# A change to a kernel

A Trainium2 kernel in Tile for eight cores. Each change is traced through the code before it is run; then its result is given, and at the end why.

## The inputs

From the reference program:

~~~python
kernel_name = 'mk_perceiver_d1_seqx_r4_216559'
~~~

The reference program's inputs, by name, type and shape, before any split over the cores:

~~~text
x: bfloat16 [1, 256, 512]
ctx_512: bfloat16 [1, 4096, 128]
L0_xattn_Wq: bfloat16 [2048, 512]
L0_xattn_w_kc_q: bfloat16 [16, 128, 384]
L0_xattn_w_kc_kv: bfloat16 [16, 128, 128]
L0_xattn_W_qr: bfloat16 [16, 384, 64]
L0_xattn_W_kr: bfloat16 [16, 128, 64]
L0_xattn_Wo: bfloat16 [512, 2048]
L0_attn_ln_w: bfloat16 [512]
L0_attn_ln_b: bfloat16 [512]
L0_attn_W_in: bfloat16 [512, 1536]
L0_attn_W_out: bfloat16 [512, 512]
L0_ffn_w1: bfloat16 [1408, 512]
L0_ffn_w2: bfloat16 [512, 1408]
L0_ffn_w3: bfloat16 [1408, 512]
~~~

## The kernel

This version passes the check below. Parts that the changes do not touch are left out, as marked.

~~~python
from contextlib import ExitStack
import numpy as np
import ml_dtypes
from concourse import mybir
import concourse.bass as bass
from concourse.mybir import AluOpType as A, ActivationFunctionType as AF, AxisListType as AX, EngineType as ET
BF = mybir.dt.bfloat16
F32 = mybir.dt.float32
F16 = mybir.dt.float16
G8 = [list(range(8))]
ALLAX = ("core_a", "core_b", "hbm")
EPS = 1e-5
SYNC = mybir.DependencyInfo(mybir.DependencyClass.Sync, mybir.DependencyReason.DATA)
def input_shard_spec():
    return {
        "ctx_512": (None, ALLAX, None),
        "L0_xattn_Wq": (ALLAX, None),
        "L0_xattn_w_kc_q": (ALLAX, None, None),
        "L0_xattn_w_kc_kv": (ALLAX, None, None),
        "L0_xattn_W_qr": (ALLAX, None, None),
        "L0_xattn_W_kr": (ALLAX, None, None),
        "L0_xattn_Wo": (None, ALLAX),
# ... lines 23 to 26 left out
def _tables():
# ... lines 28 to 49 left out
    C = np.ones((256, 2, 4, 32))
    C[..., :16] = np.cos(ang)[:, None, None, :]
    S = np.zeros((256, 2, 4, 16))
    sg = np.sin(ang) * np.tile([-1.0, 1.0], 8)[None, :]
# ... lines 54 to 63 left out
def _consts():
    bf = ml_dtypes.bfloat16
    sel = np.zeros((128, 2, 4, 32), np.float32)
    for r in range(8):
        for a in range(16):
            for qt in range(2):
                sel[16 * r + a, qt, :, 2 * a + qt] = 1.0
    i32 = np.tile(np.eye(32, dtype=np.float32), (4, 4))
    bones = np.kron(np.eye(4, dtype=np.float32), np.ones((32, 32), np.float32))
    return np.concatenate([sel.reshape(128, 256), i32, bones], axis=1).astype(bf)
def kernel(tc, ins, outs):
    nc = tc.nc
    V, S, P, T = nc.vector, nc.scalar, nc.gpsimd, nc.tensor
# ... lines 77 to 95 left out
    out = outs[0]
    def mm(o, l, r, start=True, stop=True):
        return T.matmul(o, lhsT=l, rhs=r, start=start, stop=stop)
    with ExitStack() as stack, tc.sbuf_pool(name="sb", bufs=1) as sb, tc.sbuf_pool(name="wk", bufs=1) as wk, tc.manual_schedule():
        xt = sb.tile([128, 2, 512], BF, name="xt")
        kv = sb.tile([128, 4, 128], BF, name="kv")
        kvt = sb.tile([128, 2, 4, 128], BF, name="kvt")
        cst = sb.tile([128, 512], BF, name="cst")
        wqn = sb.tile([128, 2, 512], BF, name="wqn")
        wkr = sb.tile([128, 2, 64], BF, name="wkr")
        wkcq_t = sb.tile([128, 2, 384], BF, name="wkcq_t")
        qtab = sb.tile([128, 3, 2, 256], BF, name="qtab")
        wqr = sb.tile([128, 3, 2, 64], BF, name="wqr")
        wkv_t = sb.tile([128, 2, 128], BF, name="wkv_t")
        wo_t = sb.tile([128, 4, 256], BF, name="wo_t")
        xr4 = sb.tile([128, 512], BF, name="xr4")
        rtab = sb.tile([128, 384], F32, name="rtab")
        win = sb.tile([128, 4, 1536], BF, name="win")
        wout = sb.tile([128, 4, 512], BF, name="wout")
        lr = sb.tile([128, 2, 4], BF, name="lr")
        w1n = sb.tile([88, 2, 512], BF, name="w1n")
        w3n = sb.tile([88, 2, 512], BF, name="w3n")
        w2n = sb.tile([128, 4, 176], BF, name="w2n")
# ... lines 119 to 132 left out
        idt = sb.tile([128, 128], BF, name="idt")
        ident = idt[:]
        V.memset(ident, 0.0)
        P.affine_select(out=ident, in_=ident, compare_op=A.not_equal, fill=1.0, base=0, pattern=[[-1, 128]], channel_multiplier=1)
        sel4 = cst[:, 0:256].rearrange("p (q c t) -> p q (c t)", q=2, c=4)
        i32x4 = cst[:, 256:384]
        bones = cst[:, 384:512]
        c512 = sb.tile([128, 1], BF, name="c512")
        V.memset(c512[:], 1.0 / 512.0)
        wmf = sb.tile([128, 2], F32, name="wmf")
        wmb = sb.tile([128, 2], BF, name="wmb")
        warm = sb.tile([128, 512], BF, name="warm")
        V.memset(warm[:], 0.0)
        onef = sb.tile([128, 128], F32, name="onef")
        V.memset(onef[:], 1.0)
        mhalf = sb.tile([128, 2], F32, name="mhalf")
        V.memset(mhalf[:], -0.5)
        c1536 = sb.tile([128, 1], F32, name="c1536")
        V.memset(c1536[:], 1536.0)
        n1536 = sb.tile([128, 32], F16, name="n1536")
        V.memset(n1536[:], -1536.0)
        m192 = sb.tile([128, 1], F32, name="m192")
        V.memset(m192[:], -192.0)
        wst = sb.tile([128, 4], F32, name="wst")
        V.memset(wst[:], 0.0)
        kvr = sb.tile([128, 4, 130], BF, name="kvr")
        V.memset(kvr[:, :, 128:130], 1.0)
        par = [sb.tile([128, 514], BF, name=f"par{q}") for q in range(2)]
        V.memset(par[0][:, 513:514], 0.0)
        P4 = sb.tile([128, 128], F32, name="P4")
        kvTa = sb.tile([128, 256], BF, name="kvTa")
        kvTb = sb.tile([128, 256], BF, name="kvTb")
        KV = [sb.tile([128, 8, 260], BF, name=f"KV{i}") for i in range(2)]
        KT = [sb.tile([128, 8, 256], BF, name=f"KT{i}") for i in range(2)]
        hT = sb.tile([128, 4, 258], BF, name="hT")
        V.memset(hT[:, :, 256:258], 1.0)
        nones = sb.tile([128, 128], BF, name="nones")
        V.memset(nones[:], -1.0 / 512.0)
        wqT = sb.tile([128, 4, 2, 128], BF, name="wqT")
        qkT = sb.tile([128, 2, 256], BF, name="qkT")
        W2 = sb.tile([128, 3, 2, 64], BF, name="W2")
        wkrT = sb.tile([128, 128], BF, name="wkrT")
        qT = sb.tile([128, 2, 256], BF, name="qT")
        RS = sb.tile([128, 256], F32, name="RS")
        D2 = sb.tile([128, 2, 128], F32, name="D2")
        qr = sb.tile([128, 256], BF, name="qr")
        M = sb.tile([128, 2, 512], BF, name="M")
        Mm = sb.tile([128, 2], BF, name="Mm")
        Q1 = sb.tile([128, 8, 4, 176], F16, name="Q1")
        Q3 = sb.tile([128, 8, 4, 176], F16, name="Q3")
        Q2 = sb.tile([128, 11, 512], F16, name="Q2")
        sn1 = sb.tile([128, 704], F16, name="sn1")
        sn3 = sb.tile([128, 704], F16, name="sn3")
        sA = sb.tile([128, 512], F16, name="sA")
        sB = sb.tile([48, 512], F16, name="sB")
        swb = sb.tile([128, 3], F32, name="swb")
        wp = sb.tile([128, 4, 1536], BF, name="wp")
        wop = sb.tile([128, 4, 4, 130], BF, name="wop")
        bwr = sb.tile([128, 384], F32, name="bwr")
        lwT = sb.tile([128, 8], F32, name="lwT")
        brep = sb.tile([128, 4, 32], BF, name="brep")
        xcL = sb.tile([128, 128], F32, name="xcL")
        xcN = sb.tile([32, 512], BF, name="xcN")
        mux = sb.tile([128, 2], F32, name="mux")
        ctxN = sb.tile([128, 4, 128], BF, name="ctxN")
        ctxT = sb.tile([128, 4, 128], BF, name="ctxT")
        rden = sb.tile([128, 2, 2], F32, name="rden")
        recv = [sb.tile([128, 514], BF, name=f"recv{q}") for q in range(2)]
        wsr = sb.tile([128, 8, 4], F32, name="wsr")
        KTR = sb.tile([128, 8, 128], BF, name="KTR")
        VR = sb.tile([128, 8, 128], BF, name="VR")
        fr = [sb.tile([32, 8, 256], BF, name=f"fr{w}") for w in range(2)]
# ... lines 205 to 208 left out
        def send(k, dst, src, **kw):
            incs[k] = incs.get(k, 0) + cc.remote_dma_broadcast_einops(dst, src, remote_sem=cc.sems[k], **kw)
        def wait(k, *t, block=False):
            cc.wait_inc(cc.sems[k], incs[k], acquire=list(t), block_collective=block)
        px_ = stack.enter_context(tc.psum_pool(name="px", bufs=1))
        def X(shape, dt, nm):
            return px_.tile(shape, dt, name=nm, tag="X", bufs=2)
        def OA(shape, dt, nm):
            return px_.tile(shape, dt, name=nm, tag="OA", bufs=1)
        def OB(shape, dt, nm):
            return px_.tile(shape, dt, name=nm, tag="OB", bufs=1)
        def dummy(scr, n, cols=256):
            for _ in range(n):
                mm(scr[:, 0:cols], warm[:, 0:128], warm[:, 0:cols])
        with tc.psum_pool(name="ps", bufs=1) as ps:
            def SS(nm):
                return ps.tile([128, 2, 512], F32, name=nm, tag="S", bufs=2)
            def SB(nm):
                return ps.tile([128, 2, 1024], BF, name=nm, tag="S", bufs=2)
            scr = OA([128, 512], F32, "scr")
            dummy(scr, 5, 512)
            st = wk.tile([128, 2, 6], F32, name="st")
            mv = wk.tile([128, 2, 2], F32, name="mv")
            jx = wk.tile([128, 2], BF, name="jx")
            vv = wk.tile([128, 2], F32, name="vv")
            rs = wk.tile([128, 2], F32, name="rs")
# ... lines 235 to 248 left out
            t1 = wk.tile([128, 4, 128], BF, name="t1")
            t2 = wk.tile([128, 4, 128], BF, name="t2")
# ... lines 251 to 266 left out
            nmu = wk.tile([128, 256], F32, name="nmu")
# ... lines 268 to 280 left out
            def qb_mm(c, pb):
                pbs[c] = pb
                for h in range(2):
                    mm(pb[:, 0, h * 256:(h + 1) * 256], wkcq_t[:, h, c * 128:(c + 1) * 128], qkT[:, h, :])
            def qb_ev(c):
                pb = pbs[c]
                qb = wk.tile([128, 2, 256], BF, name="qb", bufs=3)
                S.copy(qb[:].rearrange("p h q -> p (h q)"), pb[:, 0, :])
                qc = wk.tile([128, 2, 2, 256], BF, name="qc", bufs=3)
                qcs.append(qc)
                for v in range(2):
                    def rot(eng):
                        return eng.tensor_tensor(qc[:, v], qb[:], qtab[:, c, v:v + 1, :].broadcast_to([128, 2, 256]), A.mult)
# ... lines 294 to 302 left out
            def pool_qc():
                qb, qc = late["qc01"]
                P.tensor_tensor(qc[:, 1], qb[:], qtab[:, 0, 1:2, :].broadcast_to([128, 2, 256]), A.mult)
            qb_mm(0, SS("pb0"))
            qb_mm(1, SS("pb1"))
# ... lines 308 to 330 left out
            pqr = [SS("pqr0"), SS("pqr1")]
            dummy(pqr[1][:, 1, :], 3)
            for c, v in [(0, 0), (1, 0), (1, 1), (2, 0), (0, 1), (2, 1)]:
                for q in range(2):
                    for h in range(2):
                        mm(pqr[q][64 * h:64 * h + 64, 0, 0:128], (wqr, W2)[v][:, c, h, :], qcs[c][:, v, h, 128 * q:128 * q + 128], start=(c == 0 and v == 0), stop=(c == 2 and v == 1))
            jw = wk.tile([128, 1024], BF, name="qo", bufs=2)
            S.activation(jw[0:88, :], w1n[:].rearrange("p i d -> p (i d)"), AF.Abs, accum_out=wst[0:88, 0:1])
            pqt = [[OB([128, 256], F32, "pqt00"), X([128, 256], F32, "pqt01")], [X([128, 256], F32, "pqt10"), OA([128, 256], F32, "pqt11")]]
            dummy(pqt[1][1], 1)
            for q in range(2):
                V.tensor_tensor(qr[:, 128 * q:128 * q + 128], pqr[q][:, 0, 0:128], RS[:, 128 * q:128 * q + 128], A.mult)
# ... lines 343 to 348 left out
            def later(out_, in_):
                i = nc.sync.dma_start(out=out_, in_=in_)
                tc.add_manual_dep(i.ins, anchor.ins.name, SYNC, reason="after kv")
                return i
# ... lines 353 to 362 left out
            later(rtab[:], d_rtab[bass.ds(pid, 1), :, :].rearrange("o p f -> (o p) f"))
            po = [OA([128, 2, 256], F32, "poA"), OB([128, 2, 256], F32, "poB")]
            def scores(g):
                t, r = g // 8, g % 8
                pp = wk.tile([128, 2, 512], BF, name="pp", bufs=4)
# ... lines 368 to 384 left out
            def av(g, pp):
                t, r = g // 8, g % 8
                for l in range(2):
                    for q in range(2):
                        for h in range(2):
                            mm(po[h][:, q, 0:129], pp[:, l, (2 * h + q) * 128:(2 * h + q + 1) * 128],
                               KV[t][:, r, l * 130:l * 130 + 129], start=(g == 0 and l == 0 and q == 0), stop=(g == 15 and l == 1 and q == 1))
            isw = wk.tile([128, 3], F32, name="isw")
            def wsum_a():
                V.tensor_reduce(wst[0:88, 1:2], w3n[:].rearrange("p i d -> p (i d)"), AX.X, A.add, apply_absolute_value=True)
                V.tensor_reduce(wst[:, 2:3], w2n[:].rearrange("p j c -> p (j c)"), AX.X, A.add, apply_absolute_value=True)
                send(3, wsr[:], wst[:], repeat="R p f -> S p R f")
                wait(3, wsr[:])
            def wsum_b():
                wsum = late["ws"]
                pwx = X([128, 3], F32, "pwx")
                mm(pwx[:], onef[:], wsum[:])
                V.tensor_scalar(swb[:], pwx[:], 1.0 / (1408.0 * 512.0), EPS, A.mult, A.max)
                V.reciprocal(isw[:], swb[:])
            def M_m():
                pwm = X([128, 2], F32, "pwm")
                for h in range(2):
                    for j in range(4):
                        mm(pwm[:, h:h + 1], wo_t[:, j, h * 128:(h + 1) * 128], c512[:], start=(j == 0), stop=(j == 3))
                V.tensor_copy(wmf[:], pwm[:])
                V.tensor_copy(wmb[:], wmf[:])
            def M_a(h):
                pw_ = X([128, 512], BF, "pw_")
                for j in range(4):
                    T.transpose(pw_[:, j * 128:(j + 1) * 128], wo_t[:, j, h * 128:(h + 1) * 128], ident)
                woT = wk.tile([128, 512], BF, name="woT", bufs=2)
                V.tensor_scalar(woT[:], pw_[:], wmf[:, h:h + 1], None, A.subtract)
                late["woT", h] = woT
            def M_b(h):
                pm = X([128, 512], F32, "pm")
                mm(pm[:], wkv_t[:, h, :], late["woT", h][:])
                V.tensor_copy(M[:, h, :], pm[:])
            def M_c():
                pmm = X([128, 2], F32, "pmm")
                for h in range(2):
                    mm(pmm[:, h:h + 1], wkv_t[:, h, :], wmb[:, h:h + 1])
                V.tensor_copy(Mm[:], pmm[:])
            def quant(wn, k, np_):
                n = wn.shape[1] * wn.shape[2]
                wf = wn[:].rearrange("p i d -> p (i d)")
                qo = wk.tile([128, 1024], BF, name="qo", bufs=2)
                V.tensor_scalar(qo[0:np_, 0:n], wf, isw[0:np_, k:k + 1], 192.0, A.mult, A.add)
                V.tensor_scalar(qo[0:np_, 0:n], qo[0:np_, 0:n], 191.0, 193.0, A.max, A.min)
                late["qo", k] = qo
            def q13(k, sn, Qd, sem):
                qo = late["qo", k]
                px = X([128, 4, 176], BF, "px")
                for i in range(2):
                    for b in range(4):
                        T.transpose(px[:, b, 88 * i:88 * i + 88], qo[0:88, i * 512 + b:(i + 1) * 512:4], ident[0:88, 0:88])
                V.tensor_scalar(sn[:], px[:].rearrange("p c f -> p (c f)"), 192.0, None, A.subtract)
                send(sem, Qd[:].rearrange("p r b f -> p r (b f)"), sn[:], repeat="R p f -> S p R f")
            def w2t():
                qo = late["qo", 2]
                px = late["px2"] = SB("px2")
                for j in range(4):
                    T.transpose(px[:, 0, j * 128:(j + 1) * 128], qo[:, j * 176:j * 176 + 128], ident)
                for j in range(4):
                    T.transpose(px[0:48, 1, j * 128:(j + 1) * 128], qo[:, j * 176 + 128:j * 176 + 176], ident)
            def w2t_evac():
                px = late["px2"]
                S.activation(sA[:], px[:, 0, 0:512], AF.Identity, bias=m192[:])
                S.activation(sB[:], px[0:48, 1, 0:512], AF.Identity, bias=m192[0:48, :])
            def rope(src, c0, dst, ns, rr=None, bias=None, o=None, mid=None):
                o = c0 if o is None else o
                n = 128 * ns
                ka = wk.tile([128, 256], F32, name="ka", bufs=2)
                kb = wk.tile([128, 8, 8, 2], F32, name="kb", bufs=2)
# ... lines 458 to 466 left out
                if rr is None:
                    dv = dst.rearrange("p (s f) -> p s f", s=4 * ns)
                    P.tensor_tensor(dv[:, :, 0:16], kav[:, :, 0:16], kb[:, 0:4 * ns].rearrange("p s i w -> p s (i w)"), A.add)
                    P.tensor_copy(dv[:, :, 16:32], kav[:, :, 16:32])
                else:
                    V.tensor_tensor(kav[:, :, 0:16], kav[:, :, 0:16], kb[:, 0:4 * ns].rearrange("p s i w -> p s (i w)"), A.add)
                    V.scalar_tensor_tensor(dst, ka[:, 0:n], rr, bias, A.mult, A.add)
            def win_a():
                V.tensor_copy(lwT[:].rearrange("p (s b) -> p s b", s=2), lr[:])
                V.tensor_copy(brep[:], lr[:, 1, :].unsqueeze(2).broadcast_to([128, 4, 32]))
            def win_b():
                pbw = X([128, 384], F32, "pbw")
                for b in range(4):
                    for g in range(4):
                        mm(pbw[32 * g:32 * g + 32, :].rearrange("p (s h f) -> p s h f", s=3, h=4), brep[:, b, :],
                           win[:, b, :].rearrange("p (s h g f) -> p s h g f", s=3, h=4, g=4)[:, :, :, g, :], start=(b == 0), stop=(b == 3))
                bws = wk.tile([128, 384], F32, name="bws")
                V.tensor_copy(bws[:], pbw[:])
                rope(bws, 0, bwr[:, 0:256], 2)
                P.tensor_copy(bwr[:, 256:384], bws[:, 256:384])
            def win_c(b):
                V.tensor_scalar(wp[:, b, :], win[:, b, :], lwT[:, b:b + 1], None, A.mult)
            def side_x():
                st2 = wk.tile([128, 6], F32, name="st2")
                V.bn_stats(st2[:], xr4[:])
                V.bn_aggr(mux[:], st2[:])
                for c in range(4):
                    sl = slice(32 * c, 32 * c + 32)
                    V.tensor_scalar(xcL[sl, :], xr4[sl, c * 128:(c + 1) * 128], mux[sl, 0:1], None, A.subtract)
                V.tensor_scalar(xcN[:], xr4[0:32, :], mux[0:32, 0:1], None, A.subtract)
            def side_wout():
                sm = wk.tile([128, 4], F32, name="sm_")
                jk = wk.tile([128, 1024], BF, name="qa", bufs=1)
                for b in range(4):
                    V.tensor_scalar(jk[:, (b % 2) * 512:(b % 2) * 512 + 512], wout[:, b, :], 0.0, 0.0, A.add, A.add, accum_out=sm[:, b:b + 1])
                nmw = wk.tile([128, 4], F32, name="nmw")
                V.tensor_scalar(nmw[:], sm[:], 1.0 / 512.0, None, A.mult)
                V.tensor_copy(wop[:, :, :, 128], nmw[:].unsqueeze(2).broadcast_to([128, 4, 4]))
                for b in range(4):
                    P.tensor_scalar(wop[:, b, :, 0:128], wout[:, b, :].rearrange("p (c f) -> p c f", c=4), nmw[:, b:b + 1], None, A.subtract)
            def wsum_r():
                wsum = wk.tile([128, 3], F32, name="wsum")
                V.tensor_reduce(wsum[:], wsr[:, :, 0:3].rearrange("p r f -> p f r"), AX.X, A.add)
                late["ws"] = wsum
            sides = {0: [wsum_a], 2: [side_x, lambda: P.tensor_copy(P4[:], i32x4)], 3: [wsum_r, M_m],
                     4: [wsum_b, lambda: quant(w1n, 0, 88), lambda: M_a(0)], 5: [lambda: M_a(1), lambda: quant(w3n, 1, 88)],
                     6: [lambda: q13(0, sn1, Q1, 4), lambda: M_b(0)], 7: [lambda: M_b(1), side_wout], 8: [lambda: q13(1, sn3, Q3, 4), M_c],
                     9: [win_a] + [lambda b=b: win_c(b) for b in range(4)],
                     10: [lambda: quant(w2n, 2, 128)]}
            pps = [scores(0), scores(1), scores(2)]
            dummy(po[0][:].rearrange("p q f -> p (q f)"), 2)
            for g in range(16):
                if 2 < g + 2 < 16:
# ... lines 520 to 523 left out
            def project(po, pM, first, sems):
# ... lines 525 to 529 left out
                for qt in range(2):
                    S.activation(ctxN[:, 2 * qt, :], po[0][:, qt, 0:128], AF.Copy, scale=rden[:, qt, 0:1])
                    V.tensor_scalar(ctxN[:, 2 * qt + 1, :], po[1][:, qt, 0:128], rden[:, qt, 1:2], None, A.mult)
                    pct[qt] = X([128, 256], BF, "pct")
# ... lines 534 to 539 left out
                if first:
                    rcl = wk.tile([128, 4], F32, name="rcl")
                    req = wk.tile([128, 4], BF, name="req")
                    rqs = wk.tile([128, 1], BF, name="rqs")
                    rdv = rden[:].rearrange("p q h -> p (q h)")
                    V.tensor_scalar(rcl[:], rdv, 1e-28, 1e24, A.max, A.min)
                    V.scalar_tensor_tensor(req[:], rcl[:], 1.0, rdv, A.mult, A.is_equal, accum_out=rqs[:])
                pms = [pM(qt) for qt in range(2)]
                if first:
                    dummy(pms[0][0][1], 2)
                for qt in range(2):
                    main, ext = pms[qt]
# ... lines 552 to 556 left out
                    if first and qt:
                        mm(ext[:, 1:2], KV[0][:, 0, 128:129].broadcast_to([128, 128]), rqs[:])
                    V.tensor_copy(par[qt][:, 512:513], ext[:, 0:1])
                    V.tensor_copy(par[qt][:, 0:256], main[0])
# ... lines 561 to 569 left out
            def rescale(po):
                mxp = wk.tile([128, 4, 8], F32, name="mxp")
                nmx = wk.tile([128, 4], F32, name="nmx")
                for h in range(2):
                    for qt in range(2):
                        k = 2 * h + qt
                        for t in range(2):
                            for r in range(0, 8, 2):
                                sm = X([128, 512], F32, "sm")
                                mm(sm[:], qT[:, h, qt * 128:qt * 128 + 128], KT[t][:, r:r + 2, :])
                                V.tensor_reduce(mxp[:, k, 4 * t + r // 2:4 * t + r // 2 + 1], sm[:], AX.X, A.max)
                        V.tensor_reduce(nmx[:, k:k + 1], mxp[:, k, :], AX.X, A.max, negate=True)
                for h in range(2):
                    for qt in range(2):
                        k = 2 * h + qt
                        for t in range(2):
                            for r in range(8):
                                sm = X([128, 256], F32, "sm")
                                mm(sm[:], qT[:, h, qt * 128:qt * 128 + 128], KT[t][:, r, :])
                                pn = wk.tile([128, 256], BF, name="pn", bufs=2)
# ... lines 590 to 593 left out
                                ptq = wk.tile([128, 256], BF, name="ptq", bufs=2)
# ... lines 595 to 598 left out
            def pM_s(qt):
                if qt:
                    t_, u_ = OB([128, 258], F32, "pMb"), SS("pMd")
                else:
                    u_, t_ = SS("pMc"), OA([128, 258], F32, "pMa")
                return (t_[:, 0:256], u_[:, 0, 0:256]), t_[:, 256:258]
            project(po, pM_s, True, (5, 6))
            win_b()
            R1 = OB([128, 512], F32, "R1")
            mm(R1[:], i32x4[0:32, :], xcN[:], start=True, stop=False)
        with tc.psum_pool(name="pt", bufs=1, reuse_waits="tile") as pt:
            def B(tag, shape, dt, nm):
                return pt.tile(shape, dt, name=nm, tag=tag, bufs=1)
            def LT(nm):
                return X([128, 130], F32, nm)
            fli = sb.tile([1, 1], mybir.dt.int32, name="fli")
            def tail(first, R1):
                scr = B("D", [128, 512], F32, "scr2")
                L1 = LT("L1")
                def L1_mm(qt):
                    for c in range(4):
                        mm(L1[32 * c:32 * c + 32, 0:128], sel4[:, qt, 0:32], recv[qt][:, c * 128:(c + 1) * 128], start=False, stop=False)
                mm(R1[:], sel4[:, 0, :], recv[0][:, 0:512], start=False, stop=False)
                mm(L1[:, 128:129], sel4[:, 0, :], recv[0][:, 512:513], start=True, stop=False)
                L1_mm(0)
                L1_mm(1)
                mm(L1[:, 129:130], KV[0][:, 0, 128:129].broadcast_to([128, 128]), recv[1][:, 513:514], start=False, stop=False)
                mm(L1[:, 128:129], sel4[:, 1, :], recv[1][:, 512:513], start=False, stop=True)
                mm(R1[:], sel4[:, 1, :], recv[1][:, 0:512], start=False, stop=True)
                Yb = wk.tile([128, 128], BF, name="Yb")
                V.tensor_tensor(Yb[:].rearrange("p (b f) -> p f b", b=4), L1[:, 0:128].rearrange("p (f b) -> p f b", b=4), xcL[:].rearrange("p (f b) -> p f b", b=4), A.add)
                YT = wk.tile([128, 4, 32], BF, name="YT")
                V.transpose(YT[:].rearrange("p b t -> p (b t)"), Yb[:])
                L1s = wk.tile([128, 130], F32, name="L1s")
                jq = wk.tile([128, 512], BF, name="jq")
                ss1 = wk.tile([128, 1], F32, name="ss1")
                S.activation(jq[:], R1[:], AF.Square, accum_out=ss1[:])
                S.copy(L1s[:], L1[:])
                v2 = wk.tile([128, 2], F32, name="v2")
                rr = sb.tile([128, 2], F32, name="rr")
# ... lines 639 to 645 left out
                kf2 = wk.tile([128, 128], BF, name="kf2")
                def rr0():
                    V.tensor_scalar(v2[:, 0:1], ss1[:], (1.0 + EPS) / 512.0, EPS * EPS, A.mult, A.add)
                    P.tensor_tensor(rr[:, 0:1], v2[:, 0:1], mhalf[:, 0:1], A.pow)
                rope(pK, 128, kf2[:], 1, rr[:, 0:1], bwr[:, 128:256], 0, mid=rr0)
                KTs = sb.tile([128, 128], BF, name="KTs")
                V.transpose(KTs[:], kf2[:])
                Vs = sb.tile([128, 128], BF, name="Vs")
                Vf = wk.tile([128, 128], F32, name="Vf")
                S.activation(Vf[:], pVQ[:, 1, :], AF.Copy, scale=rr[:, 0:1])
                send(7 if first else 12, KTR[:], KTs[:], repeat="R p f -> S p R f")
                P.tensor_tensor(Vs[:], Vf[:], bwr[:, 256:384], A.add)
                send(8 if first else 12, VR[:], Vs[:], repeat="R (u a) f -> S (R a) u f", sizes={"a": 16})
                qf = wk.tile([128, 128], BF, name="qf")
                rope(pVQ[:, 0, :], 0, qf[:], 1, rr[:, 0:1], bwr[:, 0:128], 0)
                qTs = wk.tile([128, 128], BF, name="qTs")
# ... lines 662 to 670 left out
                if first:
                    wait(4, Q1[:], Q3[:])
                    wait(14, Q2[:])
                xrc = sb.tile([128, 129], F32, name="xrc")
                xrh = sb.tile([128, 129], BF, name="xrh")
                xrl = sb.tile([128, 129], BF, name="xrl")
                rx1 = wk.tile([128, 1], F32, name="rx1")
                x1c = wk.tile([128, 128], F32, name="x1c")
                P.tensor_tensor(x1c[:], L1s[:, 0:128], xcL[:], A.add)
                P.tensor_tensor(xrc[:, 128:129], L1s[:, 128:129], mux[:, 0:1], A.add)
                V.tensor_scalar(v2[:, 1:2], ss1[:], 1.0 / 512.0, EPS, A.mult, A.add)
                P.tensor_tensor(rr[:, 1:2], v2[:, 1:2], mhalf[:, 0:1], A.pow)
                if first:
                    P.tensor_copy(fli[:], L1s[0:1, 129:130])
                P.tensor_scalar(rx1[:], rr[:, 1:2], 1.0, None, A.add)
                P.tensor_scalar(xrc[:, 0:128], x1c[:], rx1[:], None, A.mult)
                P.tensor_copy(xrh[:], xrc[:])
                P.tensor_tensor(xrl[:], xrc[:], xrh[:], A.subtract)
                dummy(scr, 10)
                nm = wk.tile([128, 4], F32, name="nm")
                den = wk.tile([128, 4], F32, name="den")
                Pn = wk.tile([128, 4, 256], BF, name="Pn")
                pS = [B("B", [128, 256], F32, "pS0"), B("C", [128, 256], F32, "pS1"), OB([128, 256], F32, "pS2"), OA([128, 256], F32, "pS3")]
                for hh in range(4):
                    for g in range(4):
                        sl = slice(32 * g, 32 * g + 32)
                        mm(pS[hh][sl, :].rearrange("p (r t) -> p r t", r=8), qTs[sl, 32 * hh:32 * hh + 32], KTR[sl, :, 32 * hh:32 * hh + 32])
                for hh in range(4):
                    V.tensor_reduce(nm[:, hh:hh + 1], pS[hh][:], AX.X, A.max, negate=True)
                    S.activation(Pn[:, hh, :].rearrange("p (i r a) -> p r i a", i=2, r=8), pS[hh][:].rearrange("p (r i a) -> p r i a", r=8, i=2), AF.Exp, bias=nm[:, hh:hh + 1], accum_out=den[:, hh:hh + 1])
                js = wk.tile([128, 2], BF, name="js")
                S.activation(js[:], warm[:, 0:2], AF.Silu)
                RW = ((0, 384), (384, 512))
                R2 = [B("A", [128, 384], F32, "R2a"), B("D", [128, 128], F32, "R2b")]
                def r2_init(lh, pieces):
                    for w, c, a, b in pieces:
                        for ch in range(4):
                            mm(R2[w][32 * ch:32 * ch + 32, c * 128 + a - RW[w][0]:c * 128 + b - RW[w][0]], ident[:, 32 * c:32 * c + 32], (xrh, xrl)[lh][:, a:b],
                               start=(lh == 0 and c * 128 + a == RW[w][0]), stop=False)
                RP = [(0, 0, 0, 128), (0, 1, 0, 128), (0, 2, 0, 128), (1, 3, 0, 128)]
                UU = ((0, 6), (6, 11))
                def ffn1(pz, Qz, w, off, bs=range(4)):
                    u0, u1 = UU[w]
                    for b in bs:
                        for g in range(4):
                            mm(pz[32 * g:32 * g + 32, :].rearrange("p (u s a) -> p u s a", u=u1 - u0, s=2), n1536[:] if off else xqT[:, b, :],
                               Qz[:, 2 * g:2 * g + 2, b, 16 * u0:16 * u1].rearrange("p s (u a) -> p u s a", a=16), start=(off and b == 0), stop=(not off and b == 3))
                PTs = wk.tile([128, 4, 2, 128], BF, name="PTs")
                rd = wk.tile([128, 4], F32, name="rd")
                Dq = wk.tile([128, 4, 32], BF, name="Dq")
                RDs = wk.tile([128, 128], F32, name="RDs")
                pP = [X([128, 2, 2, 128], BF, "pP0"), B("B", [128, 2, 2, 128], BF, "pP1")]
                dummy(R2[1], 5, 128)
                for hh in range(4):
                    for i in range(2):
                        T.transpose(pP[hh % 2][:, hh // 2, i, :], Pn[:, hh, i * 128:(i + 1) * 128], ident)
                    if hh == 2:
                        pB = [OB([128, 192], F32, "pB0")]
                        ffn1(pB[0], Q3, 0, True, (0, 1))
                    (lambda: dummy(R2[1], 3, 128), lambda: dummy(R2[1], 3, 128), lambda: r2_init(0, RP[:2]), lambda: r2_init(0, RP[2:]))[hh]()
                    if hh == 3:
                        L2 = LT("L2")
                        mm(L2[:, 0:129], ident, xrh[:], start=True, stop=False)
                        mm(L2[:, 0:129], ident, xrl[:], start=False, stop=False)
                        V.reciprocal(rd[:], den[:])
                        V.tensor_tensor(Dq[:], i32x4[:, 0:32].unsqueeze(1).broadcast_to([128, 4, 32]), rd[:].unsqueeze(2).broadcast_to([128, 4, 32]), A.mult)
                        pRD = LT("pRD")
                        mm(pRD[:, 0:128], bones, Dq[:].rearrange("p h q -> p (h q)"))
                    V.tensor_copy(PTs[:, hh], pP[hh % 2][:, hh // 2])
                pC = B("C", [128, 128], F32, "pC")
                for hh in range(4):
                    for i in range(2):
                        for g in range(4):
                            mm(pC[32 * g:32 * g + 32, 32 * hh:32 * hh + 32], VR[:, 2 * g + i, 32 * hh:32 * hh + 32], PTs[:, hh, i, 32 * g:32 * g + 32], start=(i == 0), stop=(i == 1))
                V.tensor_copy(RDs[:], pRD[:, 0:128])
                r2_init(1, RP)
                ffn1(pB[0], Q3, 0, True, (2, 3))
                pA = [OA([128, 192], F32, "pA0"), B("B", [128, 160], F32, "pA1")]
                c2T = wk.tile([128, 4, 32], BF, name="c2T")
                V.tensor_tensor(c2T[:].rearrange("p h q -> p (h q)"), pC[:], RDs[:], A.mult)
                for w in range(2):
                    for hh in range(4):
                        for c in range(4):
                            mm(R2[w][32 * c:32 * c + 32, :].rearrange("p (c f) -> p c f", f=128), c2T[:, hh, :], wop[:, hh, 3 * w:3 * w + 3 - 2 * w, 0:128], start=False, stop=(hh == 3))
                for hh in range(4):
                    for c in range(4):
                        mm(L2[32 * c:32 * c + 32, 0:129], c2T[:, hh, :], wop[:, hh, c, 0:129], start=False, stop=(hh == 3))
                pB.append(B("A", [128, 160], F32, "pB1"))
                ffn1(pA[0], Q1, 0, True)
                ffn1(pA[1], Q1, 1, True)
                amx = wk.tile([128, 2], F32, name="amx")
                ss2 = wk.tile([128, 2], F32, name="ss2")
                jq2 = wk.tile([128, 512], BF, name="jq2")
                V.tensor_reduce(amx[:, 0:1], R2[0][:], AX.X, A.max, apply_absolute_value=True)
                P.tensor_scalar(amx[:, 0:1], amx[:, 0:1], EPS * EPS ** 0.5, None, A.max)
                S.activation(jq2[:, 0:384], R2[0][:], AF.Square, accum_out=ss2[:, 0:1])
                x2c = wk.tile([128, 128], F32, name="x2c")
                S.copy(x2c[:], L2[:, 0:128])
                vse = wk.tile([128, 1], F32, name="vse")
                P.tensor_scalar(vse[:], ss2[:, 0:1], 1.0 / 512.0, EPS, A.mult, A.add)
                V.tensor_reduce(amx[:, 1:2], R2[1][:], AX.X, A.max, apply_absolute_value=True)
                S.activation(jq2[:, 384:512], R2[1][:], AF.Square, accum_out=ss2[:, 1:2])
                ffn1(pB[1], Q3, 1, True)
                vs2 = wk.tile([128, 1], F32, name="vs2")
                P.tensor_scalar(vs2[:], ss2[:, 1:2], 1.0 / 512.0, vse[:], A.mult, A.add)
                am_ = wk.tile([128, 1], F32, name="am_")
                V.tensor_scalar(am_[:], amx[:, 0:1], amx[:, 1:2], 1.0 / 127.0, A.max, A.mult)
                rc = wk.tile([128, 1], F32, name="rc")
                V.reciprocal(rc[:], am_[:])
                xq = wk.tile([128, 128], F16, name="xq")
                V.tensor_scalar(xq[:].rearrange("p (b f) -> p f b", b=4), x2c[:].rearrange("p (f b) -> p f b", b=4), rc[:], 1536.0, A.mult, A.add)
                xqT = wk.tile([128, 4, 32], F16, name="xqT")
                V.transpose(xqT[:].rearrange("p b t -> p (b t)"), xq[:])
                rs2 = wk.tile([128, 1], F32, name="rs2")
                P.tensor_tensor(rs2[:], vs2[:], mhalf[:, 0:1], A.pow)
                for pz, Qz, w in ((pA[0], Q1, 0), (pB[0], Q3, 0), (pA[1], Q1, 1), (pB[1], Q3, 1)):
                    ffn1(pz, Qz, w, False)
                am1 = wk.tile([128, 1], F32, name="am1")
                V.tensor_scalar(am1[:], am_[:], rs2[:], EPS / 127.0, A.mult, A.max)
                hsa = wk.tile([128, 1], F32, name="hsa")
                V.tensor_tensor(hsa[:], swb[:, 0:1], am1[:], A.mult)
                x2f = wk.tile([128, 128], F32, name="x2f")
                sb_ = wk.tile([128, 1], F32, name="sb_")
                V.tensor_tensor(sb_[:], swb[:, 1:2], am1[:], A.mult)
                mu2 = wk.tile([128, 1], F32, name="mu2")
                V.tensor_copy(mu2[:], L2[:, 128:129])
                ik = wk.tile([128, 1], F32, name="ik")
                V.reciprocal(ik[:], sb_[:])
                ek = wk.tile([128, 1], F32, name="ek")
                P.tensor_scalar(ek[:], ik[:], EPS / 127.0, None, A.mult)
                kw = wk.tile([128, 1], F32, name="kw")
                P.tensor_tensor(kw[:], sb_[:], swb[:, 2:3], A.mult)
                th = wk.tile([128, 352], F32, name="th")
                ub = wk.tile([128, 352], F32, name="ub")
                ah = wk.tile([128, 2], F32, name="ah")
                SL = [slice(32 * u0, 32 * u1) for u0, u1 in UU]
                for w in range(2):
                    S.activation(th[:, SL[w]], pA[w][:], AF.Silu, scale=hsa[:])
                S.activation(x2f[:], x2c[:], AF.Identity, bias=mu2[:])
                for w in range(2):
                    V.tensor_tensor(ub[:, SL[w]], th[:, SL[w]], pB[w][:], A.mult)
                    V.tensor_reduce(ah[:, w:w + 1], ub[:, SL[w]], AX.X, A.max, apply_absolute_value=True)
                ah4 = wk.tile([128, 2, 4], F32, name="ah4")
                V.tensor_tensor(ah4[:], ah[:].unsqueeze(2).broadcast_to([128, 2, 4]),
                                bones.rearrange("p (g t) -> p g t", g=4)[:, :, 0].unsqueeze(1).broadcast_to([128, 2, 4]), A.mult)
                pmx = X([128, 8], F32, "pmx")
                scr = B("D", [128, 512], F32, "scr4")
                pO = B("C", [128, 128], F32, "pO")
                def ffn2(u, off):
                    for c in range(4):
                        mm(pO[32 * c:32 * c + 32, 0:128], n1536[:] if off else hqT[:, u, :], Q2[:, u, c * 128:(c + 1) * 128],
                           start=(off and u == 0), stop=(not off and u == 10))
                for u in range(11):
                    ffn2(u, True)
                dummy(scr, 4)
                mm(pmx[:], P4[:], ah4[:].rearrange("p w g -> p (w g)"))
                j8 = wk.tile([128, 8], F32, name="j8")
                km = wk.tile([128, 1], F32, name="km")
                V.tensor_scalar(j8[:], pmx[:], 1.0 / 127.0, ek[:], A.mult, A.max, accum_out=km[:])
                s2 = wk.tile([128, 1], F32, name="s2")
                V.reciprocal(s2[:], km[:])
                hqT = wk.tile([128, 11, 32], F16, name="hqT")
                sh = wk.tile([128, 1], F32, name="sh")
                P.tensor_tensor(sh[:], km[:], kw[:], A.mult)
                dummy(scr, 5)
                hq = wk.tile([128, 352], F16, name="hq")
                V.tensor_scalar(hq[:, 0:224], ub[:, 0:224], s2[:], 1536.0, A.mult, A.add)
                S.activation(hq[:, 224:352], ub[:, 224:352], AF.Identity, bias=c1536[:], scale=s2[:])
                for u0, u1 in ((0, 7), (7, 11)):
                    sl = slice(32 * u0, 32 * u1)
                    V.transpose(hqT[:, u0:u1, :].rearrange("p u t -> p (u t)"), hq[:, sl])
                    for u in range(u0, u1):
                        ffn2(u, False)
                fo = sb.tile([128, 128], BF, name="fo")
                V.scalar_tensor_tensor(fo[:], pO[:, 0:128], sh[:], x2f[:], A.mult, A.add)
                for w in range(2):
                    send(9 + w if first else 13, fr[w][:].rearrange("t r (c f) -> t r c f", c=2), fo[64 * w:64 * w + 64, :], repeat="R (c t) f -> S t R c f", sizes={"c": 2})
            def store(w):
                (nc.sync, S)[w].dma_start(out=out[0].rearrange("(r t) f -> t r f", r=8)[:, :, 256 * w:256 * w + 256], in_=fr[w][:])
            tail(True, R1)
            unsafe = nc.values_load(fli[:], min_val=0, max_val=128)
            with tc.If(unsafe > 0) as cmp:
                for w in range(2):
                    wait(9 + w, fr[w][:], block=True)
                po = [OA([128, 2, 256], F32, "poA"), OB([128, 2, 256], F32, "poB")]
                rescale(po)
                project(po, lambda qt: ((B("A", [128, 256], F32, "pM")[:], B("B", [128, 256], F32, "pM_")[:]), X([128, 4], F32, "pmn")), False, (11, 11))
                R1 = OB([128, 512], F32, "R1")
                mm(R1[:], i32x4[0:32, :], xcN[:], start=True, stop=False)
                tail(False, R1)
                wait(13, fr[0][:], fr[1][:])
                for w in range(2):
# ... lines 863 to 868 left out
~~~

## The check

Each version is built for the chip and then run in the instruction-level simulator with its race detector on. The run must end, and the outputs must be finite and agree with the reference within bounds. A version can fail by a data race, a semaphore race, a deadlock, NaN or inf, wrong values, a read of memory that it has not written, or a refusal by the build. The simulator fills memory that was never written with NaN and refuses most reads of bytes that still belong to an earlier tile. Tile gives a tile its slot at its first write; tiles of one tag take their slots in the order in which the code first writes them, while other ready work may be reordered; a deadlock over slots is found when the kernel is built.

## Change 1, to the kernel above

~~~diff
--- before.py
+++ after.py
@@ -700,14 +700,15 @@
                     S.activation(Pn[:, hh, :].rearrange("p (i r a) -> p r i a", i=2, r=8), pS[hh][:].rearrange("p (r i a) -> p r i a", r=8, i=2), AF.Exp, bias=nm[:, hh:hh + 1], accum_out=den[:, hh:hh + 1])
                 js = wk.tile([128, 2], BF, name="js")
                 S.activation(js[:], warm[:, 0:2], AF.Silu)
-                RW = ((0, 384), (384, 512))
-                R2 = [B("A", [128, 384], F32, "R2a"), B("D", [128, 128], F32, "R2b")]
+                RW = ((0, 256), (256, 512))
+                R2 = [B("A", [128, 257], F32, "R2a"), B("D", [128, 256], F32, "R2b")]
+                V.memset(R2[0][:, 256:257], EPS * EPS ** 0.5)
                 def r2_init(lh, pieces):
                     for w, c, a, b in pieces:
                         for ch in range(4):
                             mm(R2[w][32 * ch:32 * ch + 32, c * 128 + a - RW[w][0]:c * 128 + b - RW[w][0]], ident[:, 32 * c:32 * c + 32], (xrh, xrl)[lh][:, a:b],
                                start=(lh == 0 and c * 128 + a == RW[w][0]), stop=False)
-                RP = [(0, 0, 0, 128), (0, 1, 0, 128), (0, 2, 0, 128), (1, 3, 0, 128)]
+                RP = [(0, 0, 0, 128), (0, 1, 0, 128), (1, 2, 0, 128), (1, 3, 0, 128)]
                 UU = ((0, 6), (6, 11))
                 def ffn1(pz, Qz, w, off, bs=range(4)):
                     u0, u1 = UU[w]
@@ -724,18 +725,22 @@
                 for hh in range(4):
                     for i in range(2):
                         T.transpose(pP[hh % 2][:, hh // 2, i, :], Pn[:, hh, i * 128:(i + 1) * 128], ident)
+                    if hh < 2:
+                        dummy(R2[1], 3, 128)
                     if hh == 2:
-                        pB = [OB([128, 192], F32, "pB0")]
-                        ffn1(pB[0], Q3, 0, True, (0, 1))
-                    (lambda: dummy(R2[1], 3, 128), lambda: dummy(R2[1], 3, 128), lambda: r2_init(0, RP[:2]), lambda: r2_init(0, RP[2:]))[hh]()
-                    if hh == 3:
                         L2 = LT("L2")
                         mm(L2[:, 0:129], ident, xrh[:], start=True, stop=False)
                         mm(L2[:, 0:129], ident, xrl[:], start=False, stop=False)
+                        dummy(R2[1], 2, 128)
+                    if hh == 3:
+                        r2_init(0, RP)
                         V.reciprocal(rd[:], den[:])
                         V.tensor_tensor(Dq[:], i32x4[:, 0:32].unsqueeze(1).broadcast_to([128, 4, 32]), rd[:].unsqueeze(2).broadcast_to([128, 4, 32]), A.mult)
                         pRD = LT("pRD")
-                        mm(pRD[:, 0:128], bones, Dq[:].rearrange("p h q -> p (h q)"))
+                        for g in range(4):
+                            mm(pRD[32 * g:32 * g + 32, 0:128], bones[:, 32 * g:32 * g + 32], Dq[:].rearrange("p h q -> p (h q)"))
+                        pB = [OB([128, 192], F32, "pB0")]
+                        ffn1(pB[0], Q3, 0, True, (0,))
                     V.tensor_copy(PTs[:, hh], pP[hh % 2][:, hh // 2])
                 pC = B("C", [128, 128], F32, "pC")
                 for hh in range(4):
@@ -744,14 +749,14 @@
                             mm(pC[32 * g:32 * g + 32, 32 * hh:32 * hh + 32], VR[:, 2 * g + i, 32 * hh:32 * hh + 32], PTs[:, hh, i, 32 * g:32 * g + 32], start=(i == 0), stop=(i == 1))
                 V.tensor_copy(RDs[:], pRD[:, 0:128])
                 r2_init(1, RP)
-                ffn1(pB[0], Q3, 0, True, (2, 3))
+                ffn1(pB[0], Q3, 0, True, (1, 2, 3))
                 pA = [OA([128, 192], F32, "pA0"), B("B", [128, 160], F32, "pA1")]
                 c2T = wk.tile([128, 4, 32], BF, name="c2T")
                 V.tensor_tensor(c2T[:].rearrange("p h q -> p (h q)"), pC[:], RDs[:], A.mult)
                 for w in range(2):
                     for hh in range(4):
                         for c in range(4):
-                            mm(R2[w][32 * c:32 * c + 32, :].rearrange("p (c f) -> p c f", f=128), c2T[:, hh, :], wop[:, hh, 3 * w:3 * w + 3 - 2 * w, 0:128], start=False, stop=(hh == 3))
+                            mm(R2[w][32 * c:32 * c + 32, 0:256].rearrange("p (c f) -> p c f", f=128), c2T[:, hh, :], wop[:, hh, 2 * w:2 * w + 2, 0:128], start=False, stop=(hh == 3))
                 for hh in range(4):
                     for c in range(4):
                         mm(L2[32 * c:32 * c + 32, 0:129], c2T[:, hh, :], wop[:, hh, c, 0:129], start=False, stop=(hh == 3))
@@ -762,17 +767,16 @@
                 ss2 = wk.tile([128, 2], F32, name="ss2")
                 jq2 = wk.tile([128, 512], BF, name="jq2")
                 V.tensor_reduce(amx[:, 0:1], R2[0][:], AX.X, A.max, apply_absolute_value=True)
-                P.tensor_scalar(amx[:, 0:1], amx[:, 0:1], EPS * EPS ** 0.5, None, A.max)
-                S.activation(jq2[:, 0:384], R2[0][:], AF.Square, accum_out=ss2[:, 0:1])
                 x2c = wk.tile([128, 128], F32, name="x2c")
                 S.copy(x2c[:], L2[:, 0:128])
+                S.activation(jq2[:, 0:256], R2[0][:, 0:256], AF.Square, scale=512.0 ** -0.5, accum_out=ss2[:, 0:1])
                 vse = wk.tile([128, 1], F32, name="vse")
-                P.tensor_scalar(vse[:], ss2[:, 0:1], 1.0 / 512.0, EPS, A.mult, A.add)
+                P.tensor_scalar(vse[:], ss2[:, 0:1], EPS, None, A.add)
                 V.tensor_reduce(amx[:, 1:2], R2[1][:], AX.X, A.max, apply_absolute_value=True)
-                S.activation(jq2[:, 384:512], R2[1][:], AF.Square, accum_out=ss2[:, 1:2])
+                S.activation(jq2[:, 256:512], R2[1][:], AF.Square, scale=512.0 ** -0.5, accum_out=ss2[:, 1:2])
                 ffn1(pB[1], Q3, 1, True)
                 vs2 = wk.tile([128, 1], F32, name="vs2")
-                P.tensor_scalar(vs2[:], ss2[:, 1:2], 1.0 / 512.0, vse[:], A.mult, A.add)
+                P.tensor_tensor(vs2[:], ss2[:, 1:2], vse[:], A.add)
                 am_ = wk.tile([128, 1], F32, name="am_")
                 V.tensor_scalar(am_[:], amx[:, 0:1], amx[:, 1:2], 1.0 / 127.0, A.max, A.mult)
                 rc = wk.tile([128, 1], F32, name="rc")
@@ -785,13 +789,15 @@
                 P.tensor_tensor(rs2[:], vs2[:], mhalf[:, 0:1], A.pow)
                 for pz, Qz, w in ((pA[0], Q1, 0), (pB[0], Q3, 0), (pA[1], Q1, 1), (pB[1], Q3, 1)):
                     ffn1(pz, Qz, w, False)
-                am1 = wk.tile([128, 1], F32, name="am1")
-                V.tensor_scalar(am1[:], am_[:], rs2[:], EPS / 127.0, A.mult, A.max)
+                swe = wk.tile([128, 2], F32, name="swe")
+                V.tensor_scalar(swe[:], swb[:, 0:2], EPS / 127.0, None, A.mult)
+                swa = wk.tile([128, 2], F32, name="swa")
+                V.tensor_scalar(swa[:], swb[:, 0:2], am_[:], None, A.mult)
                 hsa = wk.tile([128, 1], F32, name="hsa")
-                V.tensor_tensor(hsa[:], swb[:, 0:1], am1[:], A.mult)
+                V.tensor_scalar(hsa[:], rs2[:], swa[:, 0:1], swe[:, 0:1], A.mult, A.max)
                 x2f = wk.tile([128, 128], F32, name="x2f")
                 sb_ = wk.tile([128, 1], F32, name="sb_")
-                V.tensor_tensor(sb_[:], swb[:, 1:2], am1[:], A.mult)
+                V.tensor_scalar(sb_[:], rs2[:], swa[:, 1:2], swe[:, 1:2], A.mult, A.max)
                 mu2 = wk.tile([128, 1], F32, name="mu2")
                 V.tensor_copy(mu2[:], L2[:, 128:129])
                 ik = wk.tile([128, 1], F32, name="ik")
@@ -810,9 +816,6 @@
                 for w in range(2):
                     V.tensor_tensor(ub[:, SL[w]], th[:, SL[w]], pB[w][:], A.mult)
                     V.tensor_reduce(ah[:, w:w + 1], ub[:, SL[w]], AX.X, A.max, apply_absolute_value=True)
-                ah4 = wk.tile([128, 2, 4], F32, name="ah4")
-                V.tensor_tensor(ah4[:], ah[:].unsqueeze(2).broadcast_to([128, 2, 4]),
-                                bones.rearrange("p (g t) -> p g t", g=4)[:, :, 0].unsqueeze(1).broadcast_to([128, 2, 4]), A.mult)
                 pmx = X([128, 8], F32, "pmx")
                 scr = B("D", [128, 512], F32, "scr4")
                 pO = B("C", [128, 128], F32, "pO")
@@ -823,7 +826,8 @@
                 for u in range(11):
                     ffn2(u, True)
                 dummy(scr, 4)
-                mm(pmx[:], P4[:], ah4[:].rearrange("p w g -> p (w g)"))
+                for g in range(4):
+                    mm(pmx[:, 2 * g:2 * g + 2], P4[32 * g:32 * g + 32, :], ah[32 * g:32 * g + 32, :])
                 j8 = wk.tile([128, 8], F32, name="j8")
                 km = wk.tile([128, 1], F32, name="km")
                 V.tensor_scalar(j8[:], pmx[:], 1.0 / 127.0, ek[:], A.mult, A.max, accum_out=km[:])
@@ -834,9 +838,11 @@
                 P.tensor_tensor(sh[:], km[:], kw[:], A.mult)
                 dummy(scr, 5)
                 hq = wk.tile([128, 352], F16, name="hq")
-                V.tensor_scalar(hq[:, 0:224], ub[:, 0:224], s2[:], 1536.0, A.mult, A.add)
                 S.activation(hq[:, 224:352], ub[:, 224:352], AF.Identity, bias=c1536[:], scale=s2[:])
-                for u0, u1 in ((0, 7), (7, 11)):
+                for u0, u1 in ((0, 4), (4, 7)):
+                    sl = slice(32 * u0, 32 * u1)
+                    V.tensor_scalar(hq[:, sl], ub[:, sl], s2[:], 1536.0, A.mult, A.add)
+                for u0, u1 in ((0, 4), (4, 7), (7, 11)):
                     sl = slice(32 * u0, 32 * u1)
                     V.transpose(hqT[:, u0:u1, :].rearrange("p u t -> p (u t)"), hq[:, sl])
                     for u in range(u0, u1):
~~~

### Trace

1. Hunks in order.
 - R2 is resplit from 384+128 to 256+256 columns. R2a (tag A) becomes [128,257] with a VectorE memset of column 256, and R2b (tag D) becomes [128,256]. RW and RP follow.
 - In the hh loop, L2 (tag X) moves to hh==2. r2_init(0), pRD and pB0 (tag OB) sit at hh==3. pRD is cut into four column tiles.
 - ffn1 offsets on pB0 are split (0,) and (1,2,3).
 - The c2T matmuls take 256 columns for each w.
 - The GpSimd clamp of amx is gone, Square takes a scale, and vse/vs2 change.
 - am1 is replaced by swe/swa.
 - ah4 is removed, and pmx is written by four K=32 matmuls.
 - hq is written in three pieces and transposed in three.

2. R2 indices. The start condition is `c * 128 + a == RW[w][0]`.
 - Piece (0,0): 0==0, start, columns 0:128.
 - Piece (0,1): 128 against 0, no start, columns 128:256.
 - Piece (1,2): 256==256, start, columns 0:128.
 - Piece (1,3): no start, columns 128:256.
 For each ch the start clears the bits of that quadrant in the whole bank, so the next piece overwrites. The bits left by `dummy(R2[1], 3, 128)` are cleared the same way. lh==1 never starts and adds. The c2T matmul for w=1 reads `wop[:, hh, 2:4, 0:128]`, which matches columns 256:512. The indices agree.

3. Does column 256 of R2a survive? `V.memset(R2[0][:, 256:257], ...)` is its only writer. By the Trainium skill's PSUM page a starting matmul clears bits and not data, and no matmul names column 256 (the c2T output is cut to `0:256`). The dtype is F32, legal for a VectorE write to PSUM. The row is 257*4 = 1028 bytes, inside one bank. VectorE and TensorE meet on one tile, and Tile serializes two engines on the same bank of one tensor. The reduce over 257 columns therefore contains EPS*sqrt(EPS), the value of the removed clamp. The Square reads `R2[0][:, 0:256]`, so the constant does not enter the sum.

4. Slots. Tag X runs pP0, L2, pRD, with two buffers.
 - L2 takes the slot of the tile before pP0, whose readers stand earlier in the code unless a left-out line differs.
 - pRD needs pP0 free. Its last reader is the hh==2 copy `V.tensor_copy(PTs[:, hh], pP[hh % 2][:, hh // 2])`, written before the hh==3 body.
 - pB0 on OB follows pS2, whose reduce and Exp are earlier.
 - pB1 on A is first written by `ffn1(pB[1], Q3, 1, True)`, after both readers of R2a.
 - scr4 on D comes after R2b's readers.
 No cycle appears.

5. L2 at hh==2 needs xrh and xrl, both fully written by GpSimd before the pS block. Columns 0:129 are started once and then added to. The tail reads 0:128 and 128:129. Nothing unwritten is read.

6. pRD: `bones[:, 32 * g:32 * g + 32]` is K=128, M=32, output partitions 32g:32g+32. Each start touches only its own quadrant. All four share the full row span, so only the column tile differs, and the skill allows different column tiles in one bank. The values are the former rows of bones.T @ Dq.

7. pB0: b=0 starts, then b=1,2,3 add, then the real pass adds with stop at b=3. No other tile lives in that bank meanwhile. The count of offset matmuls is still four per group.

8. Norm arithmetic. Square of x*512^-0.5 summed is sum/512. vse adds EPS and vs2 adds the other half, the same as before. The operands of `P.tensor_tensor(vs2[:], ss2[:, 1:2], vse[:], A.add)` are SBUF, legal for GpSimd.

9. swe/swa. hsa = max(rs2*swb*am_, swb*EPS/127). The old form was swb*max(am_*rs2, EPS/127). swb is clamped at EPS by `A.max` in wsum_b, so it is positive and the forms agree. Both pointer scalars are F32. am1 has no remaining printed reader.

10. pmx values. P4[p,m] is 1 when p%32 == m%32. For g=0, pmx[m,0:2] = ah[m%32,:]; for g=3, pmx[m,6:8] = ah[96+m%32,:]. The old order was (w,g) and the new is (g,w), but j8 is only used through its max accumulation into km. All eight columns are written. Later starts clear bits, not data, and no column is accumulated afterwards. Taken one after another the numbers are right.

11. Are the four ordered as PSUM writes? `mm(pmx[:, 2 * g:2 * g + 2], P4[32 * g:32 * g + 32, :], ah[32 * g:32 * g + 32, :])` has its operands start at partitions 0, 32, 64, 96, so each lands in a different row tile (32g, 0), K=32. M=128, so each writes all four quadrants of the one bank that holds pmx. The skill's TensorE page says matmuls in distinct row groups run concurrently, starting about 4 ns apart. Its PSUM page says different row tiles may not access one bank at the same time and that software must synchronise them, with silently wrong sums measured at one or two columns per matmul. Here it is two columns. Disjoint columns do not help, since the conflict is per bank × quadrant.

12. Does something else order them? Tile gives two TensorE instructions queue order only, which is stated not to suffice across row tiles. The loop has no instruction between its four matmuls and no semaphore. The earlier pS loop also uses 32-row tiles, but writes `pS[hh][sl, :]`, so row tile g goes to quadrant g within a bank: different quadrants. The earlier pmx used K=128, one row tile. The suspicion stays open as a fault.

13. hq. ScalarE writes 224:352 and VectorE writes 0:128 and 128:224. The transposes read 0:128, 128:224 and 224:352. u runs 0..10 once, with stop at u==10. Each range is written before its transpose, and Tile orders ScalarE's part before the last one.

14. Weighing. Slots, indices, bits, arithmetic and operands close. What remains is step 11: four row tiles write one bank × quadrant with only queue order, on every schedule. The forecast is a PSUM bank conflict at pmx. The doubt is whether the checker models overlap between matmuls of one engine, because in sequence the values are right.

Verdict before the run: it fails with a data race (chance of passing: 36 in 100).

### Result

The version failed with a data race.

~~~text
concourse.bass_interp.WorkerRaceCondition: Worker process crashed during simulation: 1 (exit code 1), 2 (exit code 1), 3 (exit code 1), 4 (exit code 1), 5 (exit code 1), 6 (exit code 1), 7 (exit code 1), 8 (exit code 1)
Worker 1 raised bass_rust.PsumBankConflict: PSUM bank conflict (core 0): PE WRITE(pmx_1323) and the earlier PE WRITE(pmx_1323) both use PSUM bank 3, partitions 0-31, and nothing orders them: the earlier instruction is PE instruction #1447 and engine PE is only synchronized with PE instructions through #1350. PSUM collision: two Tensor Engine matmuls from different row tiles (stationary operands at SBUF partitions 0 and 32, tiling mode 32x128) write the same PSUM bank quadrant (partitions 0-127 and 0-127) without ordering. The PE array runs different row tiles of one tiling mode concurrently; o [cut]
Prior Instruction I-1374 :  PE Matmult wait:S[DVE_88]>=141 out=[dt.float32@pmx_1323_set:[[8, 128], [1, 2]]] in=[dt.float32@ah_1315_set:[[2, 32], [1, 2]], dt.float32@P4_163_set:[[128, 32], [1, 128]]] start_tensor_calc=True stop_tensor_calc=True tile_size=(32, 128) tile_position=(0, 0)  layer=timed_kernel
Current Instruction I-1375 :  PE Matmult out=[dt.float32@pmx_1323_set+2:[[8, 128], [1, 2]]] in=[dt.float32@ah_1315_set+64:[[2, 32], [1, 2]], dt.float32@P4_163_set+4096:[[128, 32], [1, 128]]] start_tensor_calc=True stop_tensor_calc=True tile_size=(32, 128) tile_position=(32, 0)  layer=timed_kernel
Prior Instruction Traceback:
File "kernel.py", line 856, in kernel
tail(True, R1)
File "kernel.py", line 830, in tail
mm(pmx[:, 2 * g:2 * g + 2], P4[32 * g:32 * g + 32, :], ah[32 * g:32 * g + 32, :])
File "kernel.py", line 98, in mm
return T.matmul(o, lhsT=l, rhs=r, start=start, stop=stop)
~~~

## Trying a fix

Steps 11 and 12 found this fault. PE #1447 is the g=0 matmul and I-1375 the g=1 one, at SBUF partitions 0 and 32, both writing bank 3. A repair must keep one row tile per bank quadrant: K=128 selectors, with output blocks on column tiles, need neither masked `ah4` nor extra banks.

~~~diff
--- before.py
+++ after.py
@@ -509,5 +509,5 @@
                 V.tensor_reduce(wsum[:], wsr[:, :, 0:3].rearrange("p r f -> p f r"), AX.X, A.add)
                 late["ws"] = wsum
-            sides = {0: [wsum_a], 2: [side_x, lambda: P.tensor_copy(P4[:], i32x4)], 3: [wsum_r, M_m],
+            sides = {0: [wsum_a], 2: [side_x, lambda: P.tensor_copy(P4[:], ident)], 3: [wsum_r, M_m],
                      4: [wsum_b, lambda: quant(w1n, 0, 88), lambda: M_a(0)], 5: [lambda: M_a(1), lambda: quant(w3n, 1, 88)],
                      6: [lambda: q13(0, sn1, Q1, 4), lambda: M_b(0)], 7: [lambda: M_b(1), side_wout], 8: [lambda: q13(1, sn3, Q3, 4), M_c],
@@ -828,5 +828,6 @@
                 dummy(scr, 4)
                 for g in range(4):
-                    mm(pmx[:, 2 * g:2 * g + 2], P4[32 * g:32 * g + 32, :], ah[32 * g:32 * g + 32, :])
+                    for c in range(4):
+                        mm(pmx[32 * c:32 * c + 32, 2 * g:2 * g + 2], P4[:, 32 * g:32 * g + 32], ah[:])
                 j8 = wk.tile([128, 8], F32, name="j8")
                 km = wk.tile([128, 1], F32, name="km")
~~~

Every `pmx` matmul now contracts all 128 partitions, so only column tiles differ and each has its own quadrant. Partition 32c+i receives `ah[32g+i]` in columns 2g and 2g+1; all eight columns are written, and later starts clear only bits. SBUF use is unchanged. The risks are a left-out reader of `P4`, a refusal of 32-column F32 matmuls, and a fault in the `hq` pieces; all look small. Chance of passing: 84 in 100.

The patched version passed the check.

The run confirms that the patched version, not run on a chip, passes the check. The patch cures the fault: no two row tiles meet, and `ah4` stays removed. It gives up the four-matmul form for sixteen; four 128-column F32 selectors would keep four, at more SBUF. Neither hunk was tested alone. "A repair must keep one row tile per bank quadrant" is too strong: waits between the row tiles would also order the writes.

## Why change 1 failed

The deciding rule is in the Trainium skill's PSUM page: different row tiles may not write one bank quadrant at the same time, and software must order them. Before the change a single K=128 product wrote `pmx`, so there was one row tile and nothing to order.

The numbers on a chip could be wrong too: that page reports silently wrong sums for such writes at one or two columns per matmul.

The trace in hindsight. The forecast was right, by the true cause. Steps 11 and 12 decided it, and both hold; step 12 also sets apart the `pS` loop, whose row tile g writes quadrant g alone.

Recounted: before the patch, four products of two columns fill the eight columns of `pmx`. In the patched version four values of g times four of c give sixteen products, each of 32 partitions by two columns, which fill the same 128 by 8 block.

The result settles the doubt left in step 14: the checker does report two TensorE matmuls from different row tiles of one tiling mode that write the same PSUM bank quadrant without ordering. The patched version keeps the new R2 split, the four-part `pRD`, the scaled Square, `swe`/`swa`, the removal of `ah4` and the three-piece `hq`. Its pass supports steps 2 to 9 and 13.

Step 4 on L2's slot rested partly on left-out lines.

To carry over. When matmuls use different row tiles, as when a K=128 matmul is cut into 32-row slices at different SBUF start partitions, check whether they write the same PSUM bank quadrant. If they do, in one tiling mode, queue order and disjoint columns do not make them safe; a wait between them, or a bank or quadrant for each row tile, does.
